# A change to a kernel

A Trainium2 kernel in Tile for eight cores. Each change is traced through the code before it is run; then its result is given, and at the end why.

## The inputs

From the reference program:

~~~python
kernel_name = 'mk_early_fusion_d1_tok_img768_r4_aaea8b'
~~~

The reference program's inputs, by name, type and shape, before any split over the cores:

~~~text
x: bfloat16 [8, 3, 96, 96]
txt: bfloat16 [8, 128, 192]
L0_tok_proj_w: bfloat16 [192, 768]
L0_tok_proj_b: bfloat16 [192]
L0_tok_pos_embed: bfloat16 [1, 36, 192]
L0_attn_e: bfloat16 [2, 512, 192]
L0_attn_p: bfloat16 [2, 512, 192]
L0_attn_ln_w: bfloat16 [192]
L0_attn_W_qk: bfloat16 [12, 192]
L0_attn_W_o: bfloat16 [192, 2304]
L0_attn_wte: bfloat16 [50257, 192]
L0_ffn_ln_w: bfloat16 [192]
L0_ffn_w_router: bfloat16 [192, 16]
L0_ffn_wi: bfloat16 [16, 192, 768]
L0_ffn_wo: bfloat16 [16, 768, 192]
~~~

## The kernel

This version passes the check below.

~~~python
import math
import concourse.bass as bass
from concourse import mybir
C8 = ("core_a", "core_b", "hbm")
BF = mybir.dt.bfloat16
F16 = mybir.dt.float16
F32 = mybir.dt.float32
ALU = mybir.AluOpType
ACTF = mybir.ActivationFunctionType
AX = mybir.AxisListType.X
E = 192
H = 12
NEXP = 16
V = 50257
NW = 9408
G8 = [list(range(8))]
EPS1, EPS2 = 1e-5, 1e-6
def input_shard_spec():
    return {
        "x": (C8, None, None, None),
        "txt": (C8, None, None),
        "L0_attn_W_o": (None, C8),
        "L0_attn_wte": (None, C8),
        "L0_ffn_wi": (C8, None, None),
        "L0_ffn_wo": (C8, None, None),
    }
def kernel(tc, ins, outs):
    nc = tc.nc
    out = outs[0]
    V_, A_, P_, T_, S_ = nc.vector, nc.scalar, nc.gpsimd, nc.tensor, nc.sync
    with tc.sbuf_pool(name="sb", bufs=1) as sb, tc.psum_pool(name="pw_", bufs=3) as pw_, tc.psum_pool(name="ps_", bufs=3) as ps_, tc.psum_pool(name="pa_", bufs=2) as pa_:
        ms = tc.manual_schedule(engines={mybir.EngineType.PE, mybir.EngineType.Pool})
        ms.__enter__()
        def st(shape, dt, name):
            return sb.tile(shape, dt, name=name)
        def ps(shape, dt, name, tag="w"):
            return {"w": pw_, "s": ps_, "a": pa_}[tag].tile(shape, dt, name=name, tag=tag)
        def warm(n):
            junk = ps([128, 480], F32, "junk", "s")
            for i in range(n):
                T_.matmul(junk[:], ones[:], wt[:, i * 480 : i * 480 + 480], start=True, stop=True)
        xs = st([48, 6, 96], BF, "xs")
        H_b = st([128, E], BF, "hb")
        rows = st([13, E], BF, "rows")
        rows_f = st([1, E], BF, "rows_f")
        pw = st([96, 2, 768], BF, "pw")
        wo_n = st([96, 2, 288], BF, "wo_n")
        pos = st([36, E], BF, "pos")
        pb = st([1, E], BF, "pb")
        rt = st([96, 2, NEXP], BF, "rt")
        lnf_row = st([128, E], BF, "lnf_row")
        def xload(q, c):
            q.dma_start(out=xs[16 * c : 16 * c + 16], in_=ins["x"][0, c].rearrange("(h q) w -> q h w", q=16))
        wte = ins["L0_attn_wte"][:].rearrange("r c -> (r c)")
        wt = st([128, NW], BF, "wt")
        wtv = wte[0 : 128 * NW].rearrange("(p f) -> p f", p=128)
        NWC = [0, 2400, 4800, 7200, NW]
        def wload(i):
            return S_.dma_start(out=wt[:, NWC[i] : NWC[i + 1]], in_=wtv[:, NWC[i] : NWC[i + 1]])
        xload(S_, 0)
        xload(A_, 1)
        xload(S_, 2)
        P_.dma_start(out=rows[0:12, :], in_=ins["L0_attn_W_qk"][:, :])
        A_.dma_start(out=pw[:], in_=ins["L0_tok_proj_w"][:].rearrange("(j p) d -> p j d", p=96))
        S_.dma_start(out=H_b[:], in_=ins["txt"][0])
        A_.preload_act_table_set("natural_log_exp_and_others")
        P_.dma_start(out=rows[12:13, :], in_=ins["L0_attn_ln_w"][:].unsqueeze(0))
        S_.dma_start(out=wo_n[:], in_=ins["L0_attn_W_o"][:].rearrange("(j p) d -> p j d", p=96))
        wload(0)
        ones = st([128, 128], BF, "ones")
        V_.memset(ones[:], 1.0)
        ident = st([128, 128], BF, "ident")
        P_.affine_select(ident[:], ones[:], pattern=[[-1, 128]], compare_op=ALU.is_equal, fill=0.0, base=0, channel_multiplier=1)
        epsc = st([128, 3], F32, "epsc")
        for i, v in enumerate((1e-10 / (1 + EPS1), 1e-5, 1e-11 / (1 + EPS2))):
            V_.memset(epsc[:, i : i + 1], v)
        zeros = st([128, 128], BF, "zeros")
        V_.memset(zeros[:], 0.0)
        mask = st([128, 128], BF, "mask")
        P_.affine_select(mask[:], zeros[:], pattern=[[-1, 128]], compare_op=ALU.is_ge, fill=-1e30, base=0, channel_multiplier=1)
        nreg = st([128, 2], F32, "nreg")
        P_.iota(nreg[:], pattern=[[36, 2]], base=1, channel_multiplier=1, allow_small_or_imprecise_dtypes=True)
        P_.dma_start(out=pos[:], in_=ins["L0_tok_pos_embed"][0])
        P_.dma_start(out=pb[:], in_=ins["L0_tok_proj_b"][:].unsqueeze(0))
        P_.dma_start(out=rows_f[:], in_=ins["L0_ffn_ln_w"][:].unsqueeze(0))
        P_.dma_start(out=rt[:], in_=ins["L0_ffn_w_router"][:].rearrange("(k p) e -> p k e", p=96))
        P_.dma_start(out=lnf_row[:], in_=ins["L0_ffn_ln_w"][:].partition_broadcast(128))
        cols = st([96, 2, 13], F32, "cols")
        w2 = st([96, 2, H], F32, "w2")
        lnAs = st([96, 2], F32, "lnAs")
        def small_rows():
            rps = ps([96, 2, 14], BF, "rps")
            for k in range(2):
                T_.transpose(rps[:, k, 0:13], rows[:, k * 96 : k * 96 + 96], ident[0:13, 0:13])
            V_.tensor_copy(cols[:], rps[:, :, 0:13])
            V_.tensor_mul(w2[:], cols[:, :, 0:H], cols[:, :, 12:13].to_broadcast([96, 2, H]))
            A_.activation(w2[:], w2[:], ACTF.Square, scale=float((1.0 / math.sqrt(E)) ** 0.5 * (1 + EPS1) ** -0.5))
            V_.tensor_scalar(lnAs[:], cols[:, :, 12], float((1 + EPS1) ** -0.5), None, ALU.mult)
        xhT = st([96, 2, 164], BF, "xhT")
        vT = st([96, 2, 164], BF, "vT")
        qw = st([96, 2, H, 164], BF, "qw")
        def stats(src, n, dst, name):
            s6 = st([128, 6], F32, "s6" + name)
            V_.bn_stats(s6[0:n], src)
            V_.bn_aggr(dst, s6[0:n])
        def layernorm1(c, n, src):
            mv = st([128, 2], F32, f"mv{c}")
            stats(src, n, mv[0:n], f"a{c}")
            rs = st([128, 1], F32, f"rs{c}")
            A_.activation(rs[0:n], mv[0:n, 1:2], ACTF.Ln, bias=epsc[0:n, 0:1])
            A_.activation(rs[0:n], rs[0:n], ACTF.Exp, scale=-0.5)
            xh = st([128, E], BF, f"xh{c}")
            V_.tensor_scalar(xh[0:n], src, mv[0:n, 0:1], rs[0:n], ALU.subtract, ALU.mult)
            xtp = ps([96, 2, 128], BF, "xtp")
            lo, hi = (36, 164) if c else (0, 36)
            for k in range(2):
                T_.transpose(xtp[:, k, 0:n], xh[0:n, k * 96 : k * 96 + 96], ident[0:n, 0:n])
            V_.tensor_copy(xhT[:, :, lo:hi], xtp[:, :, 0:n])
            return xtp
        def make_vT(c, n, xtp):
            lo, hi = (36, 164) if c else (0, 36)
            for k in range(2):
                A_.mul(vT[:, k, lo:hi], xtp[:, k, 0:n], lnAs[:, k : k + 1])
        def make_qw(lo, hi, hs):
            nh = hs.stop - hs.start
            V_.tensor_tensor(
                qw[:, :, hs, lo:hi],
                xhT[:, :, lo:hi].unsqueeze(2).to_broadcast([96, 2, nh, hi - lo]),
                w2[:, :, hs].unsqueeze(3).to_broadcast([96, 2, nh, hi - lo]),
                ALU.mult,
            )
        xp = st([48, 576], BF, "xp")
        xpv = xp[:].rearrange("p (w h v) -> p w h v", w=16, h=6)
        V_.tensor_copy(xpv[:, 0:10], xs[:].rearrange("p h (v w) -> p w h v", w=16)[:, 0:10])
        P_.tensor_copy(xpv[:, 10:16], xs[:].rearrange("p h (v w) -> p w h v", w=16)[:, 10:16])
        xT = st([96, 2, 4, 36], BF, "xT")
        xps = ps([96, 2, 4, 3, 12], F32, "xps")
        for hf in range(2):
            for th in range(3):
                T_.matmul(xps[:, hf, :, th, :].rearrange("p f c -> p c f"), xp[:, th * 192 + hf * 96 : th * 192 + hf * 96 + 96], ident[0:48, 0:48], start=True, stop=True)
        for hf in range(2):
            (V_.tensor_copy if hf else A_.copy)(
                xT[:, hf].rearrange("p d (c r) -> p d c r", r=3),
                xps[:, hf].rearrange("p f t c -> p (f t) c").rearrange("p (r d) c -> p d c r", d=4),
            )
        xtpB = layernorm1(1, 128, H_b[:])
        small_rows()
        make_vT(1, 128, xtpB)
        wop = ps([96, 3, E], BF, "wop")
        for m in range(3):
            for j in range(2):
                T_.transpose(wop[:, m, j * 96 : j * 96 + 96], wo_n[:, j, m * 96 : m * 96 + 96], ident[0:96, 0:96])
        wol = st([96, 3 * E], BF, "wol")
        A_.copy(wol[:, 0:288], wop[:].rearrange("p m d -> p (m d)")[:, 0:288])
        V_.tensor_copy(wol[:, 288:576], wop[:].rearrange("p m d -> p (m d)")[:, 288:576])
        A_.copy(wt[0:1, NWC[1] : NWC[1] + 1], wol[0:1, 0:1])
        woT = st([96, 8, 3 * E], BF, "woT")
        with tc.collective(replica_groups=G8, shared_outs=[woT[:]], sems=1) as cc:
            (recv,) = cc.sems
            inc = cc.remote_dma_broadcast_einops(woT[:], wol[:], remote_sem=recv, repeat="R p f -> S p R f")
            cc.wait_inc(recv, inc, acquire=[woT[:]])
        for i in range(1, 4):
            wload(i)
        wt2 = st([81, 24], BF, "wt2")
        S_.dma_start(out=wt2[:], in_=wte[128 * NW : V * 24].rearrange("(p f) -> p f", p=81))
        wi = st([96, 2, 2, 768], BF, "wi")
        S_.dma_start(out=wi[:], in_=ins["L0_ffn_wi"][:].rearrange("e (k p) f -> p e k f", p=96))
        wo = st([128, 2, 6, E], BF, "wo")
        S_.dma_start(out=wo[:], in_=ins["L0_ffn_wo"][:].rearrange("e (p f) d -> p e f d", p=128))
        woh = woT[:].rearrange("p r f -> p (r f)").rearrange("p (h k d) -> p h k d", h=H, k=2)
        projT = st([96, 8, E], BF, "projT")
        for g in range(2):
            pt = ps([96, 4, E], BF, "pt")
            for c in range(4):
                for j in range(2):
                    T_.transpose(pt[:, c, j * 96 : j * 96 + 96], pw[:, j, (4 * g + c) * 96 : (4 * g + c + 1) * 96], ident[0:96, 0:96])
            A_.copy(projT[:, 4 * g : 4 * g + 4, :], pt[:])
        hA = ps([36, E], F32, "hA", "a")
        T_.matmul(hA[:], ident[0:36, 0:36], pos[:], start=True, stop=False)
        T_.matmul(hA[:], ones[0:1, 0:36], pb[:], start=False, stop=False)
        for db in range(4):
            for hf in range(2):
                T_.matmul(hA[:], xT[:, hf, db, :], projT[:, db * 2 + hf, :], start=False, stop=(db == 3 and hf == 1))
        make_qw(36, 164, slice(0, 3))
        make_qw(36, 164, slice(3, 6))
        Hh = st([128, E], F32, "Hh")
        PB = st([128, H, 164], BF, "PB")
        nm = st([128, H], F32, "nm")
        lB = st([128, H], F32, "lB")
        rB = st([128, H], F32, "rB")
        sBs = {}
        def scoresB(g):
            sB = sBs[g] = ps([128, 3, 164], F32, "sB", "s")
            hs = slice(3 * g, 3 * g + 3)
            T_.matmul(sB[:, :, 36:164], ident[:], mask[:].unsqueeze(1).to_broadcast([128, 3, 128]), start=True, stop=False)
            for k in range(2):
                T_.matmul(sB[:, :, 36:164], xhT[:, k, 36:164], qw[:, k, hs, 36:164], start=False, stop=(k == 1))
        def scoresBA(g):
            sB = sBs[g]
            hs = slice(3 * g, 3 * g + 3)
            for k in range(2):
                T_.matmul(sB[:, :, 0:36], xhT[:, k, 36:164], qw[:, k, hs, 0:36], start=(k == 0), stop=(k == 1))
            V_.tensor_reduce(nm[:, hs], sB[:], axis=AX, op=ALU.max, negate=True)
            for i in range(3):
                h = 3 * g + i
                A_.activation(PB[:, h, :], sB[:, i, :], ACTF.Exp, bias=nm[:, h : h + 1], accum_out=lB[:, h : h + 1])
            V_.reciprocal(rB[:, hs], lB[:, hs])
            for i in range(3):
                h = 3 * g + i
                V_.tensor_scalar(PB[:, h, :], PB[:, h, :], rB[:, h : h + 1], None, ALU.mult)
        def scoresA():
            sA = ps([36, H, 36], F32, "sA")
            for k in range(2):
                T_.matmul(sA[:], xhT[:, k, 0:36], qw[:, k, :, 0:36], start=(k == 0), stop=False)
            T_.matmul(sA[:], ident[0:36, 0:36], mask[0:36, 0:36].unsqueeze(1).to_broadcast([36, H, 36]), start=False, stop=True)
            mA = st([36, H], F32, "mA")
            V_.tensor_reduce(mA[:], sA[:], axis=AX, op=ALU.max)
            tA = st([36, H, 36], F32, "tA")
            V_.tensor_tensor(tA[:], sA[:], mA[:].unsqueeze(2).to_broadcast([36, H, 36]), ALU.subtract)
            PA = st([36, H, 36], BF, "PA")
            A_.activation(PA[:], tA[:], ACTF.Exp)
            lA = st([36, H], F32, "lA")
            V_.tensor_reduce(lA[:], PA[:], axis=AX, op=ALU.add)
            V_.reciprocal(lA[:], lA[:])
            PAn = st([36, H, 36], BF, "PAn")
            P_.tensor_tensor(PAn[:], PA[:], lA[:].unsqueeze(2).to_broadcast([36, H, 36]), ALU.mult)
            return PAn
        U = [st([36, H, E], BF, "UA"), st([128, H, E], BF, "UB")]
        def makeU(c, g):
            n, lo, hi = ((36, 0, 36), (128, 36, 164))[c]
            up = ps([128, 2, E], F32, "up")
            for k in range(2):
                T_.matmul(up[0:n], vT[:, k, lo:hi], woh[:, 2 * g : 2 * g + 2, k, :], start=(k == 0), stop=(k == 1))
            (V_.tensor_copy, A_.copy)[g % 2](U[c][:, 2 * g : 2 * g + 2, :], up[0:n])
        wacc = ps([128, 20, 24], F32, "wacc", "a")
        def wte_sum(i0, i1):
            for i in range(i0, i1):
                a, b = i * 480, min(NW, i * 480 + 480)
                T_.matmul(wacc[:].rearrange("p a b -> p (a b)")[:, 0 : b - a], ones[:], wt[:, a:b], start=(i == 0), stop=False)
        scoresB(0)
        scoresB(1)
        make_vT(0, 36, layernorm1(0, 36, hA[:]))
        A_.copy(Hh[0:36, :], hA[:])
        make_qw(0, 36, slice(0, 6))
        make_qw(0, 36, slice(6, 12))
        make_qw(36, 164, slice(6, 9))
        make_qw(36, 164, slice(9, 12))
        scoresBA(0)
        scoresBA(1)
        scoresB(2)
        scoresBA(2)
        PAn = scoresA()
        wte_sum(0, 5)
        for g in range(3):
            makeU(1, g)
        scoresB(3)
        scoresBA(3)
        for g in range(3, 6):
            makeU(1, g)
        wte_sum(5, 10)
        PTA = st([36, H, 164], BF, "PTA")
        PTB = st([128, H, 128], BF, "PTB")
        def transP(g):
            hs = slice(3 * g, 3 * g + 3)
            ptb = ps([128, 3, 128], BF, "ptb", "s")
            for i in range(3):
                T_.transpose(ptb[:, i, :], PB[:, 3 * g + i, 36:164], ident[:])
            pta = ps([36, 3, 164], BF, "pta", "s")
            for i in range(3):
                T_.transpose(pta[:, i, 36:164], PB[:, 3 * g + i, 0:36], ident[:])
            for i in range(3):
                T_.transpose(pta[:, i, 0:36], PAn[:, 3 * g + i, :], ident[0:36, 0:36])
            V_.tensor_copy(PTB[:, hs, :], ptb[:])
            A_.copy(PTA[:, hs, :], pta[:])
        aAB = ps([128, 2, E], F32, "aAB", "a")
        def attend(g):
            for h in range(3 * g, 3 * g + 3):
                T_.matmul(aAB[:, 1, :], PTB[:, h, :], U[1][:, h, :], start=(h == 0), stop=False)
            for h in range(3 * g, 3 * g + 3):
                T_.matmul(aAB[:, 1, :], PTA[:, h, 36:164], U[0][:, h, :], start=False, stop=False)
            for h in range(3 * g, 3 * g + 3):
                T_.matmul(aAB[0:36, 0, :], PTA[:, h, 0:36], U[0][:, h, :], start=False, stop=False)
        for g in range(3):
            makeU(0, g)
        transP(0)
        for g in range(3, 6):
            makeU(0, g)
        transP(1)
        wte_sum(10, 20)
        T_.matmul(wacc[:, 0, :], ones[0:81, :], wt2[:], start=False, stop=True)
        tri = st([128, 128], BF, "tri")
        P_.affine_select(tri[:], ones[:], pattern=[[1, 128]], compare_op=ALU.is_ge, fill=0.0, base=0, channel_multiplier=-1)
        iota = st([128, 1024], F16, "iota")
        P_.iota(iota[:], pattern=[[1, 1024]], base=0, channel_multiplier=0, allow_small_or_imprecise_dtypes=True)
        tab = st([1, 8, 2], F16, "tab")
        P_.iota(tab[:], pattern=[[64, 8], [512, 2]], base=-1, channel_multiplier=0, allow_small_or_imprecise_dtypes=True)
        thr = st([128, 2, 8, 2], F32, "thr")
        P_.iota(thr[:], pattern=[[0, 2], [64, 8], [512, 2]], base=64, channel_multiplier=0, allow_small_or_imprecise_dtypes=True)
        onesh = st([1, 128], F16, "onesh")
        P_.memset(onesh[:], 1.0)
        identh = st([128, 128], F16, "identh")
        P_.tensor_copy(identh[:], ident[:])
        jrow = st([1, 64], BF, "jrow")
        P_.iota(jrow[:].rearrange("o (a c) -> o a c", a=16), pattern=[[1, 16], [16, 4]], base=0, channel_multiplier=0, allow_small_or_imprecise_dtypes=True)
        iR = st([64, 16], F32, "iR")
        P_.iota(iR[:], pattern=[[64, 16]], base=0, channel_multiplier=0, allow_small_or_imprecise_dtypes=True)
        sel = st([128, 2, 2, 82], BF, "sel")
        P_.memset(sel[:], 1.0)
        for c, off in ((0, 0), (1, 36)):
            P_.affine_select(sel[:, c], sel[:, c], pattern=[[-1, 2], [-2, 82]], compare_op=ALU.is_equal, fill=0.0, base=off, channel_multiplier=1)
        mv = st([128, 2, 2], F32, "mvb")
        P_.memset(mv[:], 1.0)
        hc = st([128, 2, E], BF, "hc")
        P_.memset(hc[:, 0, :], 0.0)
        V_.reciprocal(nreg[:], nreg[:])
        jps = ps([64, 1], F32, "jps")
        T_.matmul(jps[:], jrow[:], ones[0:1, 0:1], start=True, stop=True)
        jv = st([64, 16], F32, "jv")
        V_.tensor_scalar(jv[:], iR[:], jps[:, 0:1], None, ALU.add)
        lfp = ps([96, 2], F32, "lfp")
        for k in range(2):
            T_.matmul(lfp[:, k : k + 1], rows_f[:, k * 96 : k * 96 + 96], ones[0:1, 0:1], start=True, stop=True)
        lnF_ = st([96, 2], F32, "lnF")
        V_.tensor_copy(lnF_[:], lfp[:])
        lnF = [lnF_[:, k : k + 1] for k in range(2)]
        rts = st([96, 2, NEXP], BF, "rts")
        for k in range(2):
            V_.tensor_scalar(rts[:, k, :], rt[:, k, :], lnF[k], None, ALU.mult)
        lnFs = st([96, 2], F32, "lnFs")
        V_.tensor_scalar(lnFs[:], lnF_[:], float((1 + EPS2) ** -0.5), None, ALU.mult)
        V_.tensor_scalar(lnf_row[:], lnf_row[:], float((1 + EPS2) ** -0.5), None, ALU.mult)
        av = st([128, 24], F32, "av")
        V_.tensor_reduce(av[:], wacc[:].rearrange("p a b -> p b a"), axis=AX, op=ALU.add)
        avb = st([128, 24], BF, "avb")
        V_.tensor_scalar(avb[:], av[:], -1.0 / V, None, ALU.mult)
        avg = st([128, 8, 24], BF, "avg")
        with tc.collective(replica_groups=G8, shared_outs=[avg[:]], sems=1) as cc:
            (recv,) = cc.sems
            inc = cc.remote_dma_broadcast_einops(avg[:], avb[:], remote_sem=recv, repeat="R p f -> S p R f")
            cc.wait_inc(recv, inc, acquire=[avg[:]])
        attend(0)
        transP(2)
        attend(1)
        transP(3)
        attend(2)
        avp = ps([96, 2], F32, "avp")
        for k in range(2):
            T_.matmul(avp[:, k : k + 1], avg[0:1].rearrange("p r f -> p (r f)")[:, k * 96 : k * 96 + 96], ones[0:1, 0:1], start=True, stop=True)
        avc = st([96, 2], BF, "avc")
        V_.tensor_copy(avc[:], avp[:])
        crp = ps([1, 2, E], F32, "crp")
        for g in range(6):
            for k in range(2):
                T_.matmul(crp[:], avc[:, k : k + 1], woh[:, 2 * g : 2 * g + 2, k, :], start=(g == 0 and k == 0), stop=(g == 5 and k == 1))
        cr = st([1, 2, E], BF, "cr")
        V_.tensor_copy(cr[:], crp[:])
        attend(3)
        for i in range(2):
            T_.matmul(aAB[0:36, 0, :], ones[0:1, 0:36], cr[:, i, :], start=False, stop=False)
        for i in range(2):
            T_.matmul(aAB[:, 1, :], ones[0:1, :], cr[:, i, :], start=False, stop=(i == 1))
        h2 = st([128, 2, E], F32, "h2")
        for c, n, src in ((1, 128, H_b[:]), (0, 36, Hh[0:36, :])):
            V_.scalar_tensor_tensor(h2[0:n, c, :], aAB[0:n, c, :], nreg[0:n, c : c + 1], src, ALU.mult, ALU.add)
            stats(h2[0:n, c, :], n, mv[0:n, c, :], f"b{c}")
            V_.tensor_scalar(hc[0:n, c, :], h2[0:n, c, :], mv[0:n, c, 0:1], None, ALU.subtract)
        warm(7)
        rr = st([128, 2, 2], F32, "rr")
        for i in range(2):
            A_.activation(rr[:, i, :], mv[:, :, 1], ACTF.Ln, bias=epsc[:, i + 1 : i + 2])
        A_.activation(rr[:], rr[:], ACTF.Exp, scale=-0.5)
        nzp = ps([96, 2, 256], BF, "nzp")
        nzT = st([96, 2, 256], BF, "nzT")
        for k in range(2):
            for c in (1, 0):
                T_.transpose(nzp[:, k, c * 128 : c * 128 + 128], hc[:, c, k * 96 : k * 96 + 96], ident[:])
            (V_.tensor_copy, A_.copy)[k](nzT[:, k, :], nzp[:, k, :])
        warm(1)
        lg = ps([128, 2, NEXP], F32, "lg")
        for c in range(2):
            for k in range(2):
                T_.matmul(lg[:, c, :], nzT[:, k, c * 128 : c * 128 + 128], rts[:, k, :], start=(k == 0), stop=(k == 1))
        warm(1)
        mx = st([128, 2], F32, "mx")
        V_.tensor_reduce(mx[:], lg[:], axis=AX, op=ALU.max)
        mxb = mx[:].unsqueeze(2).to_broadcast([128, 2, NEXP])
        oh = st([128, 2, NEXP], BF, "oh")
        V_.tensor_tensor(oh[:], lg[:], mxb, ALU.is_equal)
        ls = st([128, 2, NEXP], F32, "ls")
        V_.tensor_tensor(ls[:], lg[:], mxb, ALU.subtract)
        p = st([128, 2], F32, "p")
        for c in range(2):
            A_.activation(ls[:, c, :], ls[:, c, :], ACTF.Exp, scale=rr[:, 1, c : c + 1], accum_out=p[:, c : c + 1])
        V_.reciprocal(p[:], p[:])
        sc = st([128, 2], F32, "sc")
        V_.tensor_mul(sc[:], p[:], rr[:, 1, :])
        prp = ps([128, 2, NEXP], F32, "prp")
        tabr = tab[:].rearrange("o a b -> o (a b)")
        T_.matmul(prp[:], onesh[:], tabr.unsqueeze(1).to_broadcast([1, 2, NEXP]), start=True, stop=False)
        T_.matmul(prp[:, 0, :], tri[0:36, :], oh[0:36, 0, :], start=False, stop=False)
        T_.matmul(prp[:, 1, :], ones[0:36, :], oh[0:36, 0, :], start=False, stop=False)
        T_.matmul(prp[:, 1, :], tri[:], oh[:, 1, :], start=False, stop=True)
        warm(3)
        g_ = st([128, 2, NEXP], F32, "g_")
        V_.tensor_tensor(g_[:], prp[:], thr[:].rearrange("p c a b -> p c (a b)"), ALU.is_ge)
        V_.scalar_tensor_tensor(g_[:], g_[:], 4096.0, prp[:], ALU.mult, ALU.add)
        V_.tensor_tensor(g_[:], g_[:], oh[:], ALU.mult)
        slot = st([128, 2], F32, "slot")
        V_.tensor_reduce(slot[:], g_[:], axis=AX, op=ALU.add)
        D = [st([36, 1024], BF, "DA"), st([128, 1024], BF, "DB")]
        xd = st([96, 2, 8, 2, 64], BF, "xd")
        xr = st([96, 2, 8, 2, 64], BF, "xr")
        for e in range(2):
            for c, n in ((1, 128), (0, 36)):
                V_.tensor_scalar(D[c][:, e * 512 : e * 512 + 512], iota[0:n, e * 512 : e * 512 + 512], slot[0:n, c : c + 1], sc[0:n, c : c + 1], ALU.is_equal, ALU.mult)
            for k in range(2):
                xdp = ps([96, 8, 64], F32, "xdp", "s")
                T_.matmul(xdp[:], hc[:, 1, k * 96 : k * 96 + 96], D[1][:, e * 512 : e * 512 + 512], start=True, stop=False)
                T_.matmul(xdp[:], hc[0:36, 0, k * 96 : k * 96 + 96], D[0][:, e * 512 : e * 512 + 512], start=False, stop=True)
                if k:
                    A_.mul(xd[:, e, :, k, :], xdp[:], lnFs[:, k : k + 1])
                else:
                    V_.tensor_scalar(xd[:, e, :, k, :], xdp[:], lnFs[:, k : k + 1], None, ALU.mult)
            with tc.collective(replica_groups=G8, shared_outs=[xr[:, e]], sems=1) as cc:
                (recv,) = cc.sems
                inc = cc.remote_dma_broadcast_einops(
                    xr[:, e].rearrange("p r k j -> p r (k j)"), xd[:, e].rearrange("p r k j -> p r (k j)"), remote_sem=recv, rearrange="R p S f -> S p R f"
                )
                cc.wait_inc(recv, inc, acquire=[xr[:, e]])
        warm(5)
        slh = st([128, 2], F16, "slh")
        V_.tensor_copy(slh[:], slot[:])
        slp = ps([64, 164], F32, "slp")
        for c, n, lo, hi in ((0, 36, 0, 36), (1, 128, 36, 164)):
            T_.matmul(slp[:, lo:hi], slh[0:n, c : c + 1].to_broadcast([n, 64]), identh[0:n, 0:n], start=True, stop=True)
        sls = st([64, 164], F16, "sls")
        V_.tensor_copy(sls[:], slp[:])
        DT = st([64, 16, 164], BF, "DT")
        for r in range(16):
            V_.tensor_scalar(DT[:, r, :], sls[:], jv[:, r : r + 1], None, ALU.is_equal)
        pu = st([128, 2], F32, "pu")
        V_.scalar_tensor_tensor(pu[:], slot[:], 2048.0, sc[:], ALU.is_gt, ALU.mult)
        base = st([128, 2, 2, E], BF, "base")
        for c, n in ((0, 36), (1, 128)):
            u = st([128, E], F32, f"u{c}")
            P_.tensor_mul(u[0:n], hc[0:n, c, :], lnf_row[0:n])
            V_.scalar_tensor_tensor(u[0:n], u[0:n], pu[0:n, c : c + 1], h2[0:n, c, :], ALU.mult, ALU.add)
            zz = st([128, E], F32, f"zz{c}")
            V_.tensor_scalar(zz[0:n], h2[0:n, c, :], mv[0:n, c, 0:1], rr[0:n, 0, c : c + 1], ALU.subtract, ALU.mult)
            P_.tensor_add(u[0:n], u[0:n], zz[0:n])
            P_.tensor_copy(base[0:n, c, 0, :], u[0:n])
            P_.tensor_sub(base[0:n, c, 1, :], u[0:n], base[0:n, c, 0, :])
        cp = ps([82, 2, E], F32, "cp", "a")
        hT = st([128, 2, 6, 4, 8, 16], BF, "hT")
        rsend = st([128, 2, 4, E], BF, "rsend")
        ret = st([64, 2, 8, E], BF, "ret")
        for e in range(2):
            for f in range(6):
                hp = ps([128, 8, 64], F32, "hp", "s")
                for k in range(2):
                    T_.matmul(hp[:], wi[:, e, k, f:768:6], xr[:, e, :, k, :], start=(k == 0), stop=(k == 1))
                o = hT[:, e, f].rearrange("p q b c -> p b q c")
                i_ = hp[:].rearrange("p b (q c) -> p b q c", q=4)
                if f % 2:
                    V_.tensor_scalar(o, i_, 0.0, None, ALU.max)
                else:
                    A_.activation(o, i_, ACTF.Relu)
            for q in range(4):
                yp = ps([128, E], F32, "yp")
                for f in range(6):
                    T_.matmul(yp[:], hT[:, e, f, q], wo[:, e, f, :], start=(f == 0), stop=(f == 5))
                if q % 2:
                    V_.tensor_copy(rsend[:, e, q, :], yp[:])
                else:
                    A_.copy(rsend[:, e, q, :], yp[:])
            with tc.collective(replica_groups=G8, shared_outs=[ret[:, e]], sems=1) as cc:
                (recv,) = cc.sems
                inc = cc.remote_dma_broadcast_einops(
                    ret[:, e], rsend[:, e], remote_sem=recv, rearrange="R (S a) b c -> S (a b) R c"
                )
                cc.wait_inc(recv, inc, acquire=[ret[:, e]])
        for par in range(2):
            i = 0
            for lh in range(2):
                for c, n in ((0, 36), (1, 128)):
                    T_.matmul(cp[:, par, :], sel[0:n, c, par, :], base[0:n, c, lh, :], start=(i == 0 and par == 0), stop=False)
                    i += 1
        dtv = DT[:].rearrange("p r (i c) -> p r c i", c=2)
        for e in range(2):
            for par in range(2):
                for r in range(8):
                    T_.matmul(cp[:, par, :], DT[:, 8 * e + r, par : 164 : 2], ret[:, e, r, :], start=False, stop=(e == 1 and r == 7 and par == 1))
        fin = st([82, 2, E], BF, "fin")
        A_.copy(fin[:, 0, :], cp[:, 0, :])
        V_.tensor_copy(fin[:, 1, :], cp[:, 1, :])
        gF = st([82, 8, 2 * E], BF, "gF")
        with tc.collective(replica_groups=G8, shared_outs=[gF[:]], sems=1) as cc:
            (recv,) = cc.sems
            inc = cc.remote_dma_broadcast_einops(gF[:], fin[:].rearrange("p c d -> p (c d)"), remote_sem=recv, repeat="R p f -> S p R f")
            cc.wait_inc(recv, inc, acquire=[gF[:]])
        ov = out.rearrange("b (i c) e -> i b (c e)", c=2)
        S_.dma_start(out=ov[:, 0:4], in_=gF[:, 0:4])
        A_.dma_start(out=ov[:, 4:8], in_=gF[:, 4:8])
        ms.__exit__(None, None, None)
~~~

## The check

Each version is built for the chip and then run in the instruction-level simulator with its race detector on. The run must end, and the outputs must be finite and agree with the reference within bounds. A version can fail by a data race, a semaphore race, a deadlock, NaN or inf, wrong values, a read of memory that it has not written, or a refusal by the build. The simulator fills memory that was never written with NaN and refuses most reads of bytes that still belong to an earlier tile. Tile gives a tile its slot at its first write; tiles of one tag take their slots in the order in which the code first writes them, while other ready work may be reordered; a deadlock over slots is found when the kernel is built. The race detector takes semaphore waits and drains, with what follows from them, as order. Queue order serves between TensorE's matmuls and transposes, except in the row-tile case below; on another engine it does not order a compute instruction's write after an earlier compute instruction's read, whatever the distance. It also counts as data races, when nothing orders them, two engines on one PSUM bank and 32-partition quadrant, reads included; two matmuls from different row tiles of one tiling mode into one bank and quadrant; and two Pool instructions in which different Q7 cores both read or both write the same 16 partitions, the cores being counted from each operand's start partition. A wait on an engine's compute instruction covers its earlier compute instructions. Most reads of SBUF or PSUM bytes last written under another tensor's name are refused, padding included.

## Change 1, to the kernel above

~~~diff
--- before.py
+++ after.py
@@ -29,7 +29,7 @@
     out = outs[0]
     V_, A_, P_, T_, S_ = nc.vector, nc.scalar, nc.gpsimd, nc.tensor, nc.sync
     with tc.sbuf_pool(name="sb", bufs=1) as sb, tc.psum_pool(name="pw_", bufs=3) as pw_, tc.psum_pool(name="ps_", bufs=3) as ps_, tc.psum_pool(name="pa_", bufs=2) as pa_:
-        ms = tc.manual_schedule(engines={mybir.EngineType.PE, mybir.EngineType.Pool})
+        ms = tc.manual_schedule()
         ms.__enter__()
         def st(shape, dt, name):
             return sb.tile(shape, dt, name=name)
@@ -80,6 +80,7 @@
         P_.affine_select(mask[:], zeros[:], pattern=[[-1, 128]], compare_op=ALU.is_ge, fill=-1e30, base=0, channel_multiplier=1)
         nreg = st([128, 2], F32, "nreg")
         P_.iota(nreg[:], pattern=[[36, 2]], base=1, channel_multiplier=1, allow_small_or_imprecise_dtypes=True)
+        V_.reciprocal(nreg[:], nreg[:])
         P_.dma_start(out=pos[:], in_=ins["L0_tok_pos_embed"][0])
         P_.dma_start(out=pb[:], in_=ins["L0_tok_proj_b"][:].unsqueeze(0))
         P_.dma_start(out=rows_f[:], in_=ins["L0_ffn_ln_w"][:].unsqueeze(0))
@@ -88,11 +89,13 @@
         cols = st([96, 2, 13], F32, "cols")
         w2 = st([96, 2, H], F32, "w2")
         lnAs = st([96, 2], F32, "lnAs")
-        def small_rows():
-            rps = ps([96, 2, 14], BF, "rps")
-            for k in range(2):
-                T_.transpose(rps[:, k, 0:13], rows[:, k * 96 : k * 96 + 96], ident[0:13, 0:13])
-            V_.tensor_copy(cols[:], rps[:, :, 0:13])
+        def small_rows(part):
+            if part == 0:
+                rps = small_rows.t = ps([96, 2, 14], BF, "rps")
+                for k in range(2):
+                    T_.transpose(rps[:, k, 0:13], rows[:, k * 96 : k * 96 + 96], ident[0:13, 0:13])
+                return
+            V_.tensor_copy(cols[:], small_rows.t[:, :, 0:13])
             V_.tensor_mul(w2[:], cols[:, :, 0:H], cols[:, :, 12:13].to_broadcast([96, 2, H]))
             A_.activation(w2[:], w2[:], ACTF.Square, scale=float((1.0 / math.sqrt(E)) ** 0.5 * (1 + EPS1) ** -0.5))
             V_.tensor_scalar(lnAs[:], cols[:, :, 12], float((1 + EPS1) ** -0.5), None, ALU.mult)
@@ -103,27 +106,35 @@
             s6 = st([128, 6], F32, "s6" + name)
             V_.bn_stats(s6[0:n], src)
             V_.bn_aggr(dst, s6[0:n])
-        def layernorm1(c, n, src):
+        ln = {}
+        def ln_stats(c, n, src):
             mv = st([128, 2], F32, f"mv{c}")
             stats(src, n, mv[0:n], f"a{c}")
             rs = st([128, 1], F32, f"rs{c}")
             A_.activation(rs[0:n], mv[0:n, 1:2], ACTF.Ln, bias=epsc[0:n, 0:1])
             A_.activation(rs[0:n], rs[0:n], ACTF.Exp, scale=-0.5)
-            xh = st([128, E], BF, f"xh{c}")
+            ln[c] = (mv, rs)
+        def ln_norm(c, n, src):
+            mv, rs = ln[c]
+            xh = ln[c] = st([128, E], BF, f"xh{c}")
             V_.tensor_scalar(xh[0:n], src, mv[0:n, 0:1], rs[0:n], ALU.subtract, ALU.mult)
+        def ln_trans(c, n):
+            xh = ln[c]
             xtp = ps([96, 2, 128], BF, "xtp")
+            for k in range(2):
+                T_.transpose(xtp[:, k, 0:n], xh[0:n, k * 96 : k * 96 + 96], ident[0:n, 0:n])
+            ln[c] = xtp
+        def ln_evac(c, n):
             lo, hi = (36, 164) if c else (0, 36)
-            for k in range(2):
-                T_.transpose(xtp[:, k, 0:n], xh[0:n, k * 96 : k * 96 + 96], ident[0:n, 0:n])
-            V_.tensor_copy(xhT[:, :, lo:hi], xtp[:, :, 0:n])
-            return xtp
-        def make_vT(c, n, xtp):
+            V_.tensor_copy(xhT[:, :, lo:hi], ln[c][:, :, 0:n])
+        def make_vT(c, n):
+            xtp = ln[c]
             lo, hi = (36, 164) if c else (0, 36)
             for k in range(2):
                 A_.mul(vT[:, k, lo:hi], xtp[:, k, 0:n], lnAs[:, k : k + 1])
-        def make_qw(lo, hi, hs):
+        def make_qw(lo, hi, hs, eng=V_):
             nh = hs.stop - hs.start
-            V_.tensor_tensor(
+            eng.tensor_tensor(
                 qw[:, :, hs, lo:hi],
                 xhT[:, :, lo:hi].unsqueeze(2).to_broadcast([96, 2, nh, hi - lo]),
                 w2[:, :, hs].unsqueeze(3).to_broadcast([96, 2, nh, hi - lo]),
@@ -131,8 +142,8 @@
             )
         xp = st([48, 576], BF, "xp")
         xpv = xp[:].rearrange("p (w h v) -> p w h v", w=16, h=6)
-        V_.tensor_copy(xpv[:, 0:10], xs[:].rearrange("p h (v w) -> p w h v", w=16)[:, 0:10])
-        P_.tensor_copy(xpv[:, 10:16], xs[:].rearrange("p h (v w) -> p w h v", w=16)[:, 10:16])
+        V_.tensor_copy(xpv[:], xs[:].rearrange("p h (v w) -> p w h v", w=16))
+        small_rows(0)
         xT = st([96, 2, 4, 36], BF, "xT")
         xps = ps([96, 2, 4, 3, 12], F32, "xps")
         for hf in range(2):
@@ -143,16 +154,40 @@
                 xT[:, hf].rearrange("p d (c r) -> p d c r", r=3),
                 xps[:, hf].rearrange("p f t c -> p (f t) c").rearrange("p (r d) c -> p d c r", d=4),
             )
-        xtpB = layernorm1(1, 128, H_b[:])
-        small_rows()
-        make_vT(1, 128, xtpB)
+        projT = st([96, 8, E], BF, "projT")
+        pjs = []
+        def projtrans(g):
+            pt = ps([96, 4, E], BF, "pt")
+            for c in range(4):
+                for j in range(2):
+                    T_.transpose(pt[:, c, j * 96 : j * 96 + 96], pw[:, j, (4 * g + c) * 96 : (4 * g + c + 1) * 96], ident[0:96, 0:96])
+            pjs.append(pt)
+        projtrans(0)
+        ln_stats(1, 128, H_b[:])
+        small_rows(1)
+        A_.copy(projT[:, 0:4, :], pjs[0][:])
+        projtrans(1)
+        ln_norm(1, 128, H_b[:])
+        ln_trans(1, 128)
+        A_.copy(projT[:, 4:6, :], pjs[1][:, 0:2, :])
+        V_.tensor_copy(projT[:, 6:8, :], pjs[1][:, 2:4, :])
         wop = ps([96, 3, E], BF, "wop")
         for m in range(3):
             for j in range(2):
                 T_.transpose(wop[:, m, j * 96 : j * 96 + 96], wo_n[:, j, m * 96 : m * 96 + 96], ident[0:96, 0:96])
+        hA = ps([36, E], F32, "hA", "a")
+        T_.matmul(hA[:], ident[0:36, 0:36], pos[:], start=True, stop=False)
+        T_.matmul(hA[:], ones[0:1, 0:36], pb[:], start=False, stop=False)
+        for db in range(4):
+            for hf in range(2):
+                T_.matmul(hA[:], xT[:, hf, db, :], projT[:, db * 2 + hf, :], start=False, stop=(db == 3 and hf == 1))
         wol = st([96, 3 * E], BF, "wol")
-        A_.copy(wol[:, 0:288], wop[:].rearrange("p m d -> p (m d)")[:, 0:288])
-        V_.tensor_copy(wol[:, 288:576], wop[:].rearrange("p m d -> p (m d)")[:, 288:576])
+        A_.copy(wol[:, 0:384], wop[:].rearrange("p m d -> p (m d)")[:, 0:384])
+        ln_evac(1, 128)
+        V_.tensor_copy(wol[:, 384:576], wop[:].rearrange("p m d -> p (m d)")[:, 384:576])
+        make_qw(36, 164, slice(0, 3))
+        ln_stats(0, 36, hA[:])
+        make_vT(1, 128)
         A_.copy(wt[0:1, NWC[1] : NWC[1] + 1], wol[0:1, 0:1])
         woT = st([96, 8, 3 * E], BF, "woT")
         with tc.collective(replica_groups=G8, shared_outs=[woT[:]], sems=1) as cc:
@@ -168,22 +203,12 @@
         wo = st([128, 2, 6, E], BF, "wo")
         S_.dma_start(out=wo[:], in_=ins["L0_ffn_wo"][:].rearrange("e (p f) d -> p e f d", p=128))
         woh = woT[:].rearrange("p r f -> p (r f)").rearrange("p (h k d) -> p h k d", h=H, k=2)
-        projT = st([96, 8, E], BF, "projT")
-        for g in range(2):
-            pt = ps([96, 4, E], BF, "pt")
-            for c in range(4):
-                for j in range(2):
-                    T_.transpose(pt[:, c, j * 96 : j * 96 + 96], pw[:, j, (4 * g + c) * 96 : (4 * g + c + 1) * 96], ident[0:96, 0:96])
-            A_.copy(projT[:, 4 * g : 4 * g + 4, :], pt[:])
-        hA = ps([36, E], F32, "hA", "a")
-        T_.matmul(hA[:], ident[0:36, 0:36], pos[:], start=True, stop=False)
-        T_.matmul(hA[:], ones[0:1, 0:36], pb[:], start=False, stop=False)
-        for db in range(4):
-            for hf in range(2):
-                T_.matmul(hA[:], xT[:, hf, db, :], projT[:, db * 2 + hf, :], start=False, stop=(db == 3 and hf == 1))
-        make_qw(36, 164, slice(0, 3))
+        make_qw(36, 164, slice(6, 9), P_)
+        make_qw(36, 164, slice(9, 12), P_)
         make_qw(36, 164, slice(3, 6))
+        ln_norm(0, 36, hA[:])
         Hh = st([128, E], F32, "Hh")
+        A_.copy(Hh[0:36, :], hA[:])
         PB = st([128, H, 164], BF, "PB")
         nm = st([128, H], F32, "nm")
         lB = st([128, H], F32, "lB")
@@ -196,72 +221,61 @@
             for k in range(2):
                 T_.matmul(sB[:, :, 36:164], xhT[:, k, 36:164], qw[:, k, hs, 36:164], start=False, stop=(k == 1))
         def scoresBA(g):
-            sB = sBs[g]
             hs = slice(3 * g, 3 * g + 3)
             for k in range(2):
-                T_.matmul(sB[:, :, 0:36], xhT[:, k, 36:164], qw[:, k, hs, 0:36], start=(k == 0), stop=(k == 1))
-            V_.tensor_reduce(nm[:, hs], sB[:], axis=AX, op=ALU.max, negate=True)
+                T_.matmul(sBs[g][:, :, 0:36], xhT[:, k, 36:164], qw[:, k, hs, 0:36], start=(k == 0), stop=(k == 1))
+        def maxB(g):
+            hs = slice(3 * g, 3 * g + 3)
+            V_.tensor_reduce(nm[:, hs], sBs[g][:], axis=AX, op=ALU.max, negate=True)
+        def expB(g):
             for i in range(3):
                 h = 3 * g + i
-                A_.activation(PB[:, h, :], sB[:, i, :], ACTF.Exp, bias=nm[:, h : h + 1], accum_out=lB[:, h : h + 1])
+                A_.activation(PB[:, h, :], sBs[g][:, i, :], ACTF.Exp, bias=nm[:, h : h + 1], accum_out=lB[:, h : h + 1])
+        def normB(g):
+            hs = slice(3 * g, 3 * g + 3)
             V_.reciprocal(rB[:, hs], lB[:, hs])
             for i in range(3):
                 h = 3 * g + i
-                V_.tensor_scalar(PB[:, h, :], PB[:, h, :], rB[:, h : h + 1], None, ALU.mult)
+                (P_ if i == 2 else V_).tensor_scalar(PB[:, h, :], PB[:, h, :], rB[:, h : h + 1], None, ALU.mult)
+        PA = st([36, H, 36], BF, "PA")
+        PAn = st([36, H, 36], BF, "PAn")
+        mA = st([36, H], F32, "mA")
+        tA = st([36, H, 36], F32, "tA")
+        lA = st([36, H], F32, "lA")
+        sA_ = []
         def scoresA():
             sA = ps([36, H, 36], F32, "sA")
-            for k in range(2):
-                T_.matmul(sA[:], xhT[:, k, 0:36], qw[:, k, :, 0:36], start=(k == 0), stop=False)
-            T_.matmul(sA[:], ident[0:36, 0:36], mask[0:36, 0:36].unsqueeze(1).to_broadcast([36, H, 36]), start=False, stop=True)
-            mA = st([36, H], F32, "mA")
-            V_.tensor_reduce(mA[:], sA[:], axis=AX, op=ALU.max)
-            tA = st([36, H, 36], F32, "tA")
-            V_.tensor_tensor(tA[:], sA[:], mA[:].unsqueeze(2).to_broadcast([36, H, 36]), ALU.subtract)
-            PA = st([36, H, 36], BF, "PA")
+            sA_.append(sA)
+            T_.matmul(sA[:], ident[0:36, 0:36], mask[0:36, 0:36].unsqueeze(1).to_broadcast([36, H, 36]), start=True, stop=False)
+            for k in range(2):
+                T_.matmul(sA[:], xhT[:, k, 0:36], qw[:, k, :, 0:36], start=False, stop=(k == 1))
+        def softA0():
+            V_.tensor_reduce(mA[:], sA_[0][:], axis=AX, op=ALU.max)
+            V_.tensor_tensor(tA[:], sA_[0][:], mA[:].unsqueeze(2).to_broadcast([36, H, 36]), ALU.subtract)
             A_.activation(PA[:], tA[:], ACTF.Exp)
-            lA = st([36, H], F32, "lA")
+        def softA1():
             V_.tensor_reduce(lA[:], PA[:], axis=AX, op=ALU.add)
             V_.reciprocal(lA[:], lA[:])
-            PAn = st([36, H, 36], BF, "PAn")
             P_.tensor_tensor(PAn[:], PA[:], lA[:].unsqueeze(2).to_broadcast([36, H, 36]), ALU.mult)
-            return PAn
         U = [st([36, H, E], BF, "UA"), st([128, H, E], BF, "UB")]
+        ups = {}
         def makeU(c, g):
             n, lo, hi = ((36, 0, 36), (128, 36, 164))[c]
-            up = ps([128, 2, E], F32, "up")
+            up = ups[c, g] = ps([128, 2, E], F32, "up")
             for k in range(2):
                 T_.matmul(up[0:n], vT[:, k, lo:hi], woh[:, 2 * g : 2 * g + 2, k, :], start=(k == 0), stop=(k == 1))
-            (V_.tensor_copy, A_.copy)[g % 2](U[c][:, 2 * g : 2 * g + 2, :], up[0:n])
+        def evU(c, g, act):
+            n = (36, 128)[c]
+            (A_.copy if act else V_.tensor_copy)(U[c][:, 2 * g : 2 * g + 2, :], ups[c, g][0:n])
         wacc = ps([128, 20, 24], F32, "wacc", "a")
         def wte_sum(i0, i1):
             for i in range(i0, i1):
                 a, b = i * 480, min(NW, i * 480 + 480)
                 T_.matmul(wacc[:].rearrange("p a b -> p (a b)")[:, 0 : b - a], ones[:], wt[:, a:b], start=(i == 0), stop=False)
-        scoresB(0)
-        scoresB(1)
-        make_vT(0, 36, layernorm1(0, 36, hA[:]))
-        A_.copy(Hh[0:36, :], hA[:])
-        make_qw(0, 36, slice(0, 6))
-        make_qw(0, 36, slice(6, 12))
-        make_qw(36, 164, slice(6, 9))
-        make_qw(36, 164, slice(9, 12))
-        scoresBA(0)
-        scoresBA(1)
-        scoresB(2)
-        scoresBA(2)
-        PAn = scoresA()
-        wte_sum(0, 5)
-        for g in range(3):
-            makeU(1, g)
-        scoresB(3)
-        scoresBA(3)
-        for g in range(3, 6):
-            makeU(1, g)
-        wte_sum(5, 10)
         PTA = st([36, H, 164], BF, "PTA")
         PTB = st([128, H, 128], BF, "PTB")
+        pts = {}
         def transP(g):
-            hs = slice(3 * g, 3 * g + 3)
             ptb = ps([128, 3, 128], BF, "ptb", "s")
             for i in range(3):
                 T_.transpose(ptb[:, i, :], PB[:, 3 * g + i, 36:164], ident[:])
@@ -270,8 +284,11 @@
                 T_.transpose(pta[:, i, 36:164], PB[:, 3 * g + i, 0:36], ident[:])
             for i in range(3):
                 T_.transpose(pta[:, i, 0:36], PAn[:, 3 * g + i, :], ident[0:36, 0:36])
-            V_.tensor_copy(PTB[:, hs, :], ptb[:])
-            A_.copy(PTA[:, hs, :], pta[:])
+            pts[g] = (ptb, pta)
+        def evP(g):
+            hs = slice(3 * g, 3 * g + 3)
+            V_.tensor_copy(PTB[:, hs, :], pts[g][0][:])
+            A_.copy(PTA[:, hs, :], pts[g][1][:])
         aAB = ps([128, 2, E], F32, "aAB", "a")
         def attend(g):
             for h in range(3 * g, 3 * g + 3):
@@ -282,12 +299,65 @@
                 T_.matmul(aAB[0:36, 0, :], PTA[:, h, 0:36], U[0][:, h, :], start=False, stop=False)
         for g in range(3):
             makeU(0, g)
+        scoresB(0)
+        scoresB(1)
+        scoresB(2)
+        ln_trans(0, 36)
+        ln_evac(0, 36)
+        make_vT(0, 36)
+        make_qw(0, 36, slice(0, 6))
+        scoresBA(0)
+        scoresBA(1)
+        make_qw(0, 36, slice(6, 12))
+        scoresBA(2)
+        scoresA()
+        wte_sum(0, 5)
+        maxB(0)
+        expB(0)
+        maxB(1)
+        expB(1)
+        makeU(1, 0)
+        makeU(1, 1)
+        maxB(2)
+        evU(1, 0, False)
+        softA0()
+        expB(2)
+        evU(1, 1, True)
+        normB(0)
+        makeU(1, 2)
+        scoresB(3)
+        scoresBA(3)
+        makeU(1, 3)
+        maxB(3)
+        normB(1)
+        softA1()
+        expB(3)
+        evU(1, 2, False)
+        evU(1, 3, True)
+        makeU(1, 4)
+        makeU(1, 5)
+        makeU(0, 0)
+        evU(1, 4, True)
+        evU(1, 5, False)
+        normB(2)
+        evU(0, 0, True)
+        makeU(0, 1)
         transP(0)
-        for g in range(3, 6):
-            makeU(0, g)
+        evP(0)
+        normB(3)
+        evU(0, 1, False)
+        makeU(0, 2)
+        makeU(0, 3)
+        evU(0, 2, True)
+        evU(0, 3, False)
         transP(1)
-        wte_sum(10, 20)
+        evP(1)
+        wte_sum(5, 20)
         T_.matmul(wacc[:, 0, :], ones[0:81, :], wt2[:], start=False, stop=True)
+        makeU(0, 4)
+        makeU(0, 5)
+        evU(0, 4, True)
+        evU(0, 5, False)
         tri = st([128, 128], BF, "tri")
         P_.affine_select(tri[:], ones[:], pattern=[[1, 128]], compare_op=ALU.is_ge, fill=0.0, base=0, channel_multiplier=-1)
         iota = st([128, 1024], F16, "iota")
@@ -312,7 +382,6 @@
         P_.memset(mv[:], 1.0)
         hc = st([128, 2, E], BF, "hc")
         P_.memset(hc[:, 0, :], 0.0)
-        V_.reciprocal(nreg[:], nreg[:])
         jps = ps([64, 1], F32, "jps")
         T_.matmul(jps[:], jrow[:], ones[0:1, 0:1], start=True, stop=True)
         jv = st([64, 16], F32, "jv")
@@ -328,7 +397,7 @@
             V_.tensor_scalar(rts[:, k, :], rt[:, k, :], lnF[k], None, ALU.mult)
         lnFs = st([96, 2], F32, "lnFs")
         V_.tensor_scalar(lnFs[:], lnF_[:], float((1 + EPS2) ** -0.5), None, ALU.mult)
-        V_.tensor_scalar(lnf_row[:], lnf_row[:], float((1 + EPS2) ** -0.5), None, ALU.mult)
+        P_.tensor_scalar(lnf_row[:], lnf_row[:], float((1 + EPS2) ** -0.5), None, ALU.mult)
         av = st([128, 24], F32, "av")
         V_.tensor_reduce(av[:], wacc[:].rearrange("p a b -> p b a"), axis=AX, op=ALU.add)
         avb = st([128, 24], BF, "avb")
@@ -340,8 +409,10 @@
             cc.wait_inc(recv, inc, acquire=[avg[:]])
         attend(0)
         transP(2)
+        evP(2)
         attend(1)
         transP(3)
+        evP(3)
         attend(2)
         avp = ps([96, 2], F32, "avp")
         for k in range(2):
@@ -360,15 +431,12 @@
         for i in range(2):
             T_.matmul(aAB[:, 1, :], ones[0:1, :], cr[:, i, :], start=False, stop=(i == 1))
         h2 = st([128, 2, E], F32, "h2")
+        warm(4)
         for c, n, src in ((1, 128, H_b[:]), (0, 36, Hh[0:36, :])):
             V_.scalar_tensor_tensor(h2[0:n, c, :], aAB[0:n, c, :], nreg[0:n, c : c + 1], src, ALU.mult, ALU.add)
             stats(h2[0:n, c, :], n, mv[0:n, c, :], f"b{c}")
             V_.tensor_scalar(hc[0:n, c, :], h2[0:n, c, :], mv[0:n, c, 0:1], None, ALU.subtract)
-        warm(7)
         rr = st([128, 2, 2], F32, "rr")
-        for i in range(2):
-            A_.activation(rr[:, i, :], mv[:, :, 1], ACTF.Ln, bias=epsc[:, i + 1 : i + 2])
-        A_.activation(rr[:], rr[:], ACTF.Exp, scale=-0.5)
         nzp = ps([96, 2, 256], BF, "nzp")
         nzT = st([96, 2, 256], BF, "nzT")
         for k in range(2):
@@ -376,6 +444,9 @@
                 T_.transpose(nzp[:, k, c * 128 : c * 128 + 128], hc[:, c, k * 96 : k * 96 + 96], ident[:])
             (V_.tensor_copy, A_.copy)[k](nzT[:, k, :], nzp[:, k, :])
         warm(1)
+        for i in range(2):
+            A_.activation(rr[:, i, :], mv[:, :, 1], ACTF.Ln, bias=epsc[:, i + 1 : i + 2])
+        A_.activation(rr[:], rr[:], ACTF.Exp, scale=-0.5)
         lg = ps([128, 2, NEXP], F32, "lg")
         for c in range(2):
             for k in range(2):
@@ -391,9 +462,6 @@
         p = st([128, 2], F32, "p")
         for c in range(2):
             A_.activation(ls[:, c, :], ls[:, c, :], ACTF.Exp, scale=rr[:, 1, c : c + 1], accum_out=p[:, c : c + 1])
-        V_.reciprocal(p[:], p[:])
-        sc = st([128, 2], F32, "sc")
-        V_.tensor_mul(sc[:], p[:], rr[:, 1, :])
         prp = ps([128, 2, NEXP], F32, "prp")
         tabr = tab[:].rearrange("o a b -> o (a b)")
         T_.matmul(prp[:], onesh[:], tabr.unsqueeze(1).to_broadcast([1, 2, NEXP]), start=True, stop=False)
@@ -407,12 +475,16 @@
         V_.tensor_tensor(g_[:], g_[:], oh[:], ALU.mult)
         slot = st([128, 2], F32, "slot")
         V_.tensor_reduce(slot[:], g_[:], axis=AX, op=ALU.add)
+        V_.reciprocal(p[:], p[:])
+        sc = st([128, 2], F32, "sc")
+        V_.tensor_mul(sc[:], p[:], rr[:, 1, :])
         D = [st([36, 1024], BF, "DA"), st([128, 1024], BF, "DB")]
         xd = st([96, 2, 8, 2, 64], BF, "xd")
         xr = st([96, 2, 8, 2, 64], BF, "xr")
         for e in range(2):
             for c, n in ((1, 128), (0, 36)):
                 V_.tensor_scalar(D[c][:, e * 512 : e * 512 + 512], iota[0:n, e * 512 : e * 512 + 512], slot[0:n, c : c + 1], sc[0:n, c : c + 1], ALU.is_equal, ALU.mult)
+        for e in range(2):
             for k in range(2):
                 xdp = ps([96, 8, 64], F32, "xdp", "s")
                 T_.matmul(xdp[:], hc[:, 1, k * 96 : k * 96 + 96], D[1][:, e * 512 : e * 512 + 512], start=True, stop=False)
@@ -421,35 +493,43 @@
                     A_.mul(xd[:, e, :, k, :], xdp[:], lnFs[:, k : k + 1])
                 else:
                     V_.tensor_scalar(xd[:, e, :, k, :], xdp[:], lnFs[:, k : k + 1], None, ALU.mult)
+        recvs = []
+        for e in range(2):
             with tc.collective(replica_groups=G8, shared_outs=[xr[:, e]], sems=1) as cc:
                 (recv,) = cc.sems
                 inc = cc.remote_dma_broadcast_einops(
                     xr[:, e].rearrange("p r k j -> p r (k j)"), xd[:, e].rearrange("p r k j -> p r (k j)"), remote_sem=recv, rearrange="R p S f -> S p R f"
                 )
                 cc.wait_inc(recv, inc, acquire=[xr[:, e]])
-        warm(5)
         slh = st([128, 2], F16, "slh")
         V_.tensor_copy(slh[:], slot[:])
         slp = ps([64, 164], F32, "slp")
         for c, n, lo, hi in ((0, 36, 0, 36), (1, 128, 36, 164)):
             T_.matmul(slp[:, lo:hi], slh[0:n, c : c + 1].to_broadcast([n, 64]), identh[0:n, 0:n], start=True, stop=True)
+        warm(5)
         sls = st([64, 164], F16, "sls")
         V_.tensor_copy(sls[:], slp[:])
         DT = st([64, 16, 164], BF, "DT")
-        for r in range(16):
-            V_.tensor_scalar(DT[:, r, :], sls[:], jv[:, r : r + 1], None, ALU.is_equal)
+        def makeDT(r0, r1):
+            for r in range(r0, r1):
+                V_.tensor_scalar(DT[:, r, :], sls[:], jv[:, r : r + 1], None, ALU.is_equal)
         pu = st([128, 2], F32, "pu")
         V_.scalar_tensor_tensor(pu[:], slot[:], 2048.0, sc[:], ALU.is_gt, ALU.mult)
+        s1 = st([128, 2], F32, "s1")
+        V_.tensor_scalar(s1[:], rr[:, 0, :], 1.0, None, ALU.add)
+        b1 = st([128, 2], F32, "b1")
+        V_.scalar_tensor_tensor(b1[:], mv[:, :, 0], -1.0, rr[:, 0, :], ALU.mult, ALU.mult)
         base = st([128, 2, 2, E], BF, "base")
         for c, n in ((0, 36), (1, 128)):
             u = st([128, E], F32, f"u{c}")
+            zz = st([128, E], F32, f"zz{c}")
+            A_.activation(zz[0:n], h2[0:n, c, :], ACTF.Identity, bias=b1[0:n, c : c + 1], scale=s1[0:n, c : c + 1])
             P_.tensor_mul(u[0:n], hc[0:n, c, :], lnf_row[0:n])
-            V_.scalar_tensor_tensor(u[0:n], u[0:n], pu[0:n, c : c + 1], h2[0:n, c, :], ALU.mult, ALU.add)
-            zz = st([128, E], F32, f"zz{c}")
-            V_.tensor_scalar(zz[0:n], h2[0:n, c, :], mv[0:n, c, 0:1], rr[0:n, 0, c : c + 1], ALU.subtract, ALU.mult)
+            P_.tensor_scalar(u[0:n], u[0:n], pu[0:n, c : c + 1], None, ALU.mult)
             P_.tensor_add(u[0:n], u[0:n], zz[0:n])
             P_.tensor_copy(base[0:n, c, 0, :], u[0:n])
             P_.tensor_sub(base[0:n, c, 1, :], u[0:n], base[0:n, c, 0, :])
+        makeDT(0, 8)
         cp = ps([82, 2, E], F32, "cp", "a")
         hT = st([128, 2, 6, 4, 8, 16], BF, "hT")
         rsend = st([128, 2, 4, E], BF, "rsend")
@@ -465,6 +545,7 @@
                     V_.tensor_scalar(o, i_, 0.0, None, ALU.max)
                 else:
                     A_.activation(o, i_, ACTF.Relu)
+        for e in range(2):
             for q in range(4):
                 yp = ps([128, E], F32, "yp")
                 for f in range(6):
@@ -479,6 +560,8 @@
                     ret[:, e], rsend[:, e], remote_sem=recv, rearrange="R (S a) b c -> S (a b) R c"
                 )
                 cc.wait_inc(recv, inc, acquire=[ret[:, e]])
+            if e == 0:
+                makeDT(8, 16)
         for par in range(2):
             i = 0
             for lh in range(2):
~~~

### Trace

1. Hunks in order.
 - The schedule becomes manual for every engine.
 - `V_.reciprocal(nreg[:], nreg[:])` moves up, next to its iota.
 - `small_rows` splits into two parts. `layernorm1` splits into `ln_stats`, `ln_norm`, `ln_trans` and `ln_evac`. `make_vT` takes its PSUM tile from `ln[c]`. `make_qw` gets an engine argument.
 - The `xp` copy goes wholly to Vector. The `projT`, `wop` and `hA` work moves (tags "w" and "a").
 - Two `make_qw` calls go to Pool. `scoresBA`, `scoresA`, `makeU` and `transP` lose their evacuations to `maxB`, `expB`, `normB`, `softA0/1`, `evU` and `evP`.
 - The main attention order is rewritten after `for g in range(3): makeU(0, g)`.
 - `lnf_row` scaling moves to Pool, the `rr` and `p` work moves, and the `xd`, `base`, `DT` and expert loops are reordered. `s1` and `b1` are new.

2. Early "w" slots, of which there are three.
 First writes run `rps`, `xps`, `pt`(0), `pt`(1), `xtp`(1), `wop`.
 `pt`(1) needs one release. `V_.tensor_copy(cols[:], small_rows.t[:, :, 0:13])` ends `rps` and is written before `projtrans(1)`. Its inputs are PE transposes already issued.
 `xtp`(1) can use the slot of `xps`, read out by the two `xT` copies. `wop` can use that of `pt`(0), read by `A_.copy(projT[:, 0:4, :], pjs[0][:])`. All these readers precede the tile that needs the slot, so there is no cycle here.

3. First norm and its columns.
 `ln_stats(1, ...)` writes `mv` and `rs`, `ln_norm` writes `xh`, `ln_trans(1, 128)` writes `xtp`, and `ln_evac(1, 128)` writes `xhT[:, :, 36:164]`.
 `make_vT(1, 128)` then writes `vT[:, k, 36:164]` with `lnAs`, set in `small_rows(1)`. The first `make_qw` reads columns 36 to 163 after `ln_evac(1, 128)`. This closes for chunk 1.
 Columns 0 to 35 of `xhT` and `vT` have no writer yet.

4. `hA` is the first "a" tile. Its matmuls read `xT`, `projT`, `pos` and `pb`.
 `projT` columns 0 to 3 come from `pjs[0]`, 4 to 5 from Scalar and 6 to 7 from Vector, all before the `hA` loop. `ln_stats(0, 36, hA[:])`, `ln_norm(0, 36, hA[:])` and `A_.copy(Hh[0:36, :], hA[:])` read it afterwards. None of these writes `vT`.
 `ln_norm(0, ...)` only leaves `xh0` in SBUF.

5. Pool additions.
 `make_qw(36, 164, slice(6, 9), P_)` has SBUF inputs `xhT` and `w2` and SBUF output `qw`. The Trainium skill's PSUM page bars Pool from PSUM, and no PSUM operand appears. Every operand starts at partition 0, so each Q7 core keeps its own 16 partitions.
 `normB` gives head 3g+2 to Pool, with `PB` and `rB` in SBUF. The new `u` scaling by `pu` and the `lnf_row` scaling are also SBUF only. No fault found.

6. The new attention order starts with lines that the diff leaves as context:
 `for g in range(3):` / `makeU(0, g)`, followed by the added `scoresB(0)`.
 Do those three calls have their inputs? For c=0, `n, lo, hi` is `36, 0, 36`. The matmul is `T_.matmul(up[0:n], vT[:, k, lo:hi], woh[:, 2 * g : 2 * g + 2, k, :], ...)`, with stationary operand `vT[:, k, 0:36]`.

7. Who writes `vT[:, k, 0:36]`? Only `A_.mul(vT[:, k, lo:hi], xtp[:, k, 0:n], lnAs[:, k : k + 1])` with c=0, that is `make_vT(0, 36)`.
 In the old code `make_vT(0, 36, layernorm1(0, 36, hA[:]))` preceded the scores, and these calls came after it.
 In the new code that line is removed. `make_vT(0, 36)` now stands after `scoresB(2)`, `ln_trans(0, 36)` and `ln_evac(0, 36)`, all below the three `makeU(0, g)` calls.
 The trips are g=0, k=0: `vT[:, 0, 0:36]`; g=1, k=0: the same columns; g=2, k=1: `vT[:, 1, 0:36]`. All six matmuls come before the write.

8. Could the scheduler move the read after the write?
 Tile derives dependencies from the access history in trace order. A read traced before a write makes the write wait for the read, not the reverse. PE was under manual order already and remains so.
 The PE transposes of `ln_trans(0, 36)`, which feed `make_vT(0, 36)`, also lie after these matmuls on the PE queue, so the writer cannot run first.
 `vT` does have a slot, since chunk 1 wrote columns 36 to 163. However, no line memsets `vT` or writes columns 0 to 35 earlier. Those bytes are unwritten on every schedule.

9. Does the moving operand matter? `woh` is a view of `woT`, acquired by `cc.wait_inc(recv, inc, acquire=[woT[:]])`, so it is written.
 The result tiles `ups[0, 0..2]` are overwritten in the dictionary by later `makeU(0, 0)`, `makeU(0, 1)` and `makeU(0, 2)`. The early ones are never evacuated, so their contents reach no output. The read itself is still one of never-written memory, which the check refuses.

10. Would a slot deadlock at build come sooner?
 The three early `up` tiles can take the slots of `pt`(1), `xtp`(1) and `wop`, whose readers are all earlier: the `projT` copies, `ln_evac`/`make_vT(1, 128)` and the `wol` copies. With only matmuls as accessors, each early `up` can be released after them.
 Next come `xtp`(0), `sA` and `up`(1,0), then `up`(1,1) after `make_vT(0, 36)` frees `xtp`(0).
 `up`(1,2) follows `evU(1, 0, False)` and `softA0()`. Later `up`(1,4), (1,5) and (0,0) fill three slots, and all three evacuations precede `makeU(0, 1)`. No cycle appears.

11. Tags "s" and "a".
 `sB` 0 to 2 fill "s". `scoresB(3)` follows `expB(0)`, and each `transP` pair follows earlier releases.
 "a" holds `hA` and `wacc`, then `aAB` after the last `hA` reader. `cp` comes after `av` has read `wacc`. No deadlock.

12. Remaining places, briefly.
 `PAn` is written in `softA1()` before `transP(0)`, and `normB(0..3)` each precede their `transP`. The second `makeU(0, 0)` to `makeU(0, 5)` come after `make_vT(0, 36)`, so the real `U[0]` is right.
 `zz` with scale 1+rr and bias -mean*rr equals h2 plus its normalised value, matching the old sum. `makeDT(8, 16)` precedes the `DT` matmuls. `s1` and `b1` add 64 bytes per partition, each being padded to 32.

13. Weighing. The only fault found is certain on every schedule: the leftover `for g in range(3): makeU(0, g)` reads `vT[:, :, 0:36]` before `make_vT(0, 36)` writes it. The build's slot and operand checks show no earlier obstacle. The memory holds the NaN fill, so a NaN report on the way is the alternative label, but the direct event is a read of unwritten memory. The forecast is failure by that read.

Verdict before the run: it reads memory that it has not written, or goes out of bounds (chance of passing: 4 in 100).

### Result

The version read memory that it had not written, or went out of bounds.

~~~text
concourse.bass_interp.WorkerFailure: Worker process crashed during simulation: 1 (exit code 1), 2 (exit code 1), 3 (exit code 1), 4 (exit code 1), 5 (exit code 1), 6 (exit code 1), 8 (exit code 1)
Worker 1 raised RuntimeError: Attempt to read data for sbuf tensor vT_155 (id: 27) accessed memory that's uninitialized
(The other workers' errors are in this exception's `raised`, and on stderr.)
~~~

## Trying a fix

Steps 6 to 8 found this fault. The `vT_155` of worker 1's RuntimeError is their tile `vT`, columns 0 to 35, read uninitialized by the leftover `makeU(0, g)` loop. The loop must go: as step 9 says, its results are never evacuated, and all six calls recur after `make_vT(0, 36)`.

~~~diff
--- before.py
+++ after.py
@@ -298,6 +298,4 @@
             for h in range(3 * g, 3 * g + 3):
                 T_.matmul(aAB[0:36, 0, :], PTA[:, h, 0:36], U[0][:, h, :], start=False, stop=False)
-        for g in range(3):
-            makeU(0, g)
         scoresB(0)
         scoresB(1)
~~~

The remaining calls `makeU(0, 0)` to `makeU(0, 5)` all follow `make_vT(0, 36)`, and each has its `evU`. With three fewer "w" tiles, `xtp`(0), `sA` and `up`(1,0) take the slots of `pt`(1), `xtp`(1) and `wop`, whose readers are all written earlier, so no slot cycle appears. The risk is a fault that the early stop hid, in the reordered expert part or the new `zz` arithmetic; none was found there. Chance of passing: 87 in 100.

The patched version passed the check.

The run confirms that deleting the loop clears the read and that no second fault follows, though the patched version was not run on a chip. The patch cures the fault and adds no order. It gives up only products that nothing used. "All six calls recur" is false: the loop made three `makeU` calls with six matmuls, and those three calls recur.

## Why change 1 failed

The check supplies the deciding rule: a matmul's read of operand memory that was never written is refused, even where the result is discarded. In the passing kernel, `make_vT(0, 36, layernorm1(0, 36, hA[:]))` stood before the loop and protected its reads.

By the code only the checker objects. The early products are never evacuated, because `ups[c, g]` is rebound, and later tiles in those slots begin with transposes or `start=True`, so garbage would reach no output (not run on a chip).

The trace in hindsight. The forecast was right, by the true cause. Steps 6 to 8 decided it. Step 7 is false where it says the old `make_vT(0, 36, ...)` "preceded the scores": `scoresB(0)` and `scoresB(1)` stood before it, and it preceded the `scoresBA` calls and the loop. Step 12 is false in "The second `makeU(0, 0)` to `makeU(0, 5)`": the leftover loop covers g = 0 to 2, so `makeU(0, 3)` to `makeU(0, 5)` occur once. The result settles the doubt in step 13 between a NaN report and a refused read. The failing version reached the simulator, so its build had found no deadlock over slots, which supports steps 2, 10 and 11; the patched version passed too, but it lacks the early `up` tiles of step 10.

To carry over. When a producer is moved below lines that a diff shows as unchanged context, check each leftover call's exact column range for an earlier writer, even if its result is discarded.
